# Linear recurrence, softmax attention and routed experts over four sequences

A Trainium2 kernel in raw Bass, and a series of changes to it. Each change is traced through the code, then its result is given.

Each engine runs its own instruction stream inside `nc.Block()`, and semaphores alone order the engines. A loop over four batches normalises, runs the recurrence with `tensor_tensor_scan`, projects queries, keys and values, and sends high and low parts of queries and keys through DRAM into `qpack` and `kpack`, which have two slots. Sixteen quads of four heads follow: the tensor engine writes row scores into banks 0 to 3 (the opening sixteen pairs into banks 4 to 7) for the vector engine's `maxima`, and column scores into banks 4 to 6 for the scalar engine's `exps`, then weighs values into bank 7 (`PV_BANK`). Positions counted by `row_full`, `row_free`, `col_full` and `col_free` release the score banks, `o_saved` releases bank 7, and `pv_done` releases the eight entries of `prob`. Eight blocks of 512 tokens then pass through eight experts, and SP stores each finished block.

## The inputs

The reference program's inputs, by name, type and shape:

~~~text
L0_attn_u: float32 [4, 1024, 128]
L0_attn_nu_log: float32 [64]
L0_attn_theta_log: float32 [64]
L0_attn_gamma_log: float32 [64]
L0_attn_B_re: float32 [64, 128]
L0_attn_B_im: float32 [64, 128]
L0_attn_C_re: float32 [128, 64]
L0_attn_C_im: float32 [128, 64]
L0_attn_D: float32 [128, 128]
L0_ffn_ln1_w: float32 [128]
L0_ffn_ln2_w: float32 [128]
L0_ffn_wq: float32 [128, 128]
L0_ffn_wk: float32 [128, 128]
L0_ffn_wv: float32 [128, 128]
L0_ffn_wo: float32 [128, 128]
L0_ffn_gate_w: float32 [8, 128]
L0_ffn_w1: float32 [8, 256, 128]
L0_ffn_w2: float32 [8, 128, 256]
L0_ffn_w3: float32 [8, 256, 128]
~~~

## The kernel

This version passes the check below. Parts that the changes do not touch are left out, as marked.

~~~python
from contextlib import ExitStack
import numpy as np
import concourse.bass as bass
from concourse import mybir
F32 = mybir.dt.float32
BF16 = mybir.dt.bfloat16
F32R = mybir.dt.float32r
I32 = mybir.dt.int32
U32 = mybir.dt.uint32
ALU = mybir.AluOpType
ACT = mybir.ActivationFunctionType
AX_X = mybir.AxisListType.X
P = 128
B, L, H = 4, 1024, 128
NS = 64
NH, HD = 16, 8
NE, INTER = 8, 256
TILES = L // P
HQ = 4
NQ = NH // HQ
QUADS = B * NQ
HALF = 512
PARTS = 2
CROSS = PARTS * PARTS * HD
ROWS = CROSS + PARTS
ODD = 64
VW = 32
BLOCKS = B * L // HALF
IC = INTER // P
EPS = 1e-5
ROUND = 1.5 * 2.0 ** 23
TWO_PI = (6.28125, 0.0019350051879882812, 3.0199159819567e-07)
def rsqrt_seed(eng, step, v, y, t):
    step(eng.tensor_scalar(t.bitcast(I32), v.bitcast(I32), 1, None, ALU.logical_shift_right))
    step(eng.tensor_scalar(y.bitcast(I32), t.bitcast(I32), -1.0, float(0x5F3759DF), ALU.mult, ALU.add))
def rsqrt_newton(eng, step, v, y, t):
    step(eng.scalar_tensor_tensor(t, y, -0.5, y, ALU.mult, ALU.mult))
    step(eng.tensor_tensor(t, t, v, ALU.mult))
    step(eng.scalar_tensor_tensor(y, t, 1.5, y, ALU.add, ALU.mult))
def rsqrt_steps(eng, step, v, y, t):
    rsqrt_seed(eng, step, v, y, t)
    for _ in range(3):
        rsqrt_newton(eng, step, v, y, t)
def build_program(nc, x, nu2, theta2, gamma_row, b_pack, b_swap, c_re_t, c_im_t, d_t, ln1, ln2,
                  wq_t, wk_t, wv_t, wo_t, gate_t, w1_t, w3_t, w2_t, out):
    nc.disable_value_cache = True
    ctx = ExitStack()
    with ctx:
        def sb(name, shape, dt=F32):
            return ctx.enter_context(nc.sbuf_tensor(name, shape, dt))
        def sem(name):
            return ctx.enter_context(nc.semaphore(name))
        q_parts = nc.dram_tensor("q_parts", [QUADS * PARTS * HD, HQ * L], F32).ap()
        k_parts = nc.dram_tensor("k_parts", [QUADS * PARTS * HD, HQ * L], F32).ap()
        ps = ctx.enter_context(nc.psum_tensor("ps", [P, 8, 512], F32))
        with nc.sbuf_tensor("split_parts", [P, 4, B * L], F32R) as split_parts:
            w13_hi, w13_lo, h_hi, h_lo = (split_parts[:, i, :] for i in range(4))
        ws = sb("ws", [P, 4, L])
        wk4 = sb("wk4", [P, 4, L])
        vall = sb("vall", [P, QUADS, TILES, HQ * HD])
        w13 = sb("w13", [P, 2, NE, INTER])
        xacc = sb("xacc", [P, B * TILES, H])
        zres = sb("zres", [P, B * TILES, H])
        att = sb("att", [P, QUADS, TILES, HQ * HD])
        wB = sb("wB", [P, 2, P])
        wC = sb("wC", [P, 2, H])
# ... lines 67 to 142 left out
        h_sum, h_ready, h_acc = sem("h_sum"), sem("h_ready"), sem("h_acc")
        w_split, hi_split = sem("w_split"), sem("hi_split")
        h_kept, e2_in, e2_out = sem("h_kept"), sem("e2_in"), sem("e2_out")
        routed = sem("routed")
        up_done, gate_done, hid_done, down_done, added = (
            sem("up_done"), sem("gate_done"), sem("hid_done"), sem("down_done"), sem("added"))
        stored = sem("stored")
        def bank(i, n=1):
            return ps[:, i:i + n, :].rearrange("p a n -> p (a n)")
        block = ctx.enter_context(nc.Block())
        UNITS = 2 * TILES * HQ
        JOB = UNITS // 2
        PAIRS = UNITS // 2
        RING = 8
        START = 3
        TURN = 5
        LEAD = 24
        PACK = 16 * (2 * PARTS + 2 * PARTS * PARTS + 2 * PARTS * PARTS)
        ROW_ITEMS = PAIRS + 2
        COL_ITEMS = UNITS + 2
        ROW_SKEW = LEAD - 1
        PV_BANK = 7
        def row_pos(g, i, opening=False):
            return ROW_SKEW + 2 * g + i + (1 if g >= 3 or opening else 0) + (1 if g >= 11 else 0)
        O_LATE, O_OWN = ROW_SKEW + 6, ROW_SKEW + 23
        def pair_pos(p, opening=False):
            if p < LEAD:
                return p if opening else row_pos(4 + p // 2, p % 2) - ROW_ITEMS
            return row_pos((p - LEAD) // 2, (p - LEAD) % 2, opening and p < PAIRS - 2)
        def col_pos(v, last=False):
            return 1 + v + (1 if v >= 4 * (TURN + 1) else 0) + (1 if v >= JOB + 4 * (TURN + 1) and not last else 0)
        M_OWN, M_NEXT = col_pos(4 * (TURN + 1)) - 1, col_pos(JOB + 4 * (TURN + 1)) - 1
        LAST_ROWS = (QUADS - 1) * ROW_ITEMS
        O_LAST = LAST_ROWS + pair_pos(PAIRS - 1) + 1
        LAST_COLS = (QUADS - 1) * COL_ITEMS
        def row_banks(pos):
            return 2 * (pos % 2)
        def col_bank(pos):
            return 4 + pos % 3
        AT_A, AT_O, AT_H, AT_G, AT_R = 0, 1, 8, 10, 12
        LAST_A, LAST_O, LAST_H, LAST_G, LAST_R = 8, 9, 12, 13, 15
        FIRST_BANKS, BANKS = (2, 3), (6, 7)
        FINAL_BANK = 5
        scale = float(np.float32(1.0) / np.sqrt(np.float32(HD)))
        @block.sync
        def _(sp):
            for b in range(B):
                sp.dma_start(xacc[:, b * TILES:(b + 1) * TILES, :],
                             x[b].rearrange("(t p) h -> p t h", p=P)).then_inc(x_in, 16)
            for dst, src in ((w13[:, 0], w1_t), (w13[:, 1], w3_t), (w2[:, :], w2_t)):
                sp.dma_start(dst, src).then_inc(wl_in, 16)
            def save_parts(b):
                for part, (ready, first) in enumerate(((hi_ready, 1), (lo_ready, 3))):
                    for w, dram in enumerate((q_parts, k_parts)):
                        sp.wait_ge(ready, b * 2 + (w + first))
                        for j in range(NQ):
                            row = (j * PARTS + part) * HD
                            sp.dma_start(
                                dram[bass.ds(b * (NQ * PARTS * HD) + row, HD), :]
                                .rearrange("d (h l) -> (d h) l", h=HQ),
                                qk2[32 * j:32 * j + 32, w, part, :].bitcast(F32)).then_inc(parts_out, 16)
            def load_k(n, slot):
                for par in range(2):
                    for g in range(PARTS):
                        r = par * ODD + g * PARTS * HD
                        sp.dma_start(
                            kpack[r:r + PARTS * HD, slot, :, :].bitcast(F32),
                            k_parts[bass.ds(n * (PARTS * HD), PARTS * HD), :]
                            .rearrange("r (a b l) -> r a b l", b=2, l=L)[:, :, par, :]).then_inc(pack_in[slot], 16)
            def load_q(n, slot, half):
                for par in range(2):
                    for g in range(PARTS):
                        for o in range(PARTS):
                            r = par * ODD + (g * PARTS + o) * HD
                            sp.dma_start(
                                qpack[r:r + HD, slot, half, :, :].bitcast(F32),
                                q_parts[bass.ds(n * (PARTS * HD) + g * HD, HD), :]
                                .rearrange("r (a b l) -> r a b l", b=2, l=L)[:, :, par, half * HALF:(half + 1) * HALF]
                            ).then_inc(pack_in[slot], 16)
            def place_maxima(slot, half):
                for par in range(2):
                    r = par * ODD + CROSS
                    sp.dma_start(
                        qpack[r:r + PARTS, slot, half, :, :].rearrange("p a q -> p (a q)").bitcast(F32),
                        mtr[16 * par:16 * par + 16, :]).then_inc(m_placed, 16)
            BATCH_PARTS = 16 * 2 * PARTS * NQ
            with sp.Fori(0, B - 1) as b:
                save_parts(b)
            sp.wait_ge(parts_out, (B - 1) * BATCH_PARTS)
            for n in range(2):
                load_k(n, n)
                load_q(n, n, 0)
                load_q(n, n, 1)
            save_parts(B - 1)
            sp.wait_ge(col_free, 1)
            place_maxima(0, 0)
            sp.wait_ge(parts_out, B * BATCH_PARTS)
            with sp.Fori(0, QUADS // 2 - 1) as i:
                for slot in range(2):
                    base = i * (2 * COL_ITEMS) + slot * COL_ITEMS
                    n = 2 * i + (2 + slot)
                    sp.wait_ge(col_free, base + (M_OWN + 1))
                    place_maxima(slot, 1)
                    sp.wait_ge(col_full, base + (col_pos(JOB - 1) + 1))
                    load_q(n, slot, 0)
                    sp.wait_ge(col_free, base + (M_NEXT + 1))
                    place_maxima(1 - slot, 0)
                    sp.wait_ge(col_full, base + (col_pos(UNITS - 1) + 1))
                    load_k(n, slot)
                    load_q(n, slot, 1)
            sp.wait_ge(col_free, LAST_COLS - COL_ITEMS + (M_OWN + 1))
            place_maxima(0, 1)
            sp.wait_ge(col_free, LAST_COLS - COL_ITEMS + (M_NEXT + 1))
            place_maxima(1, 0)
            sp.wait_ge(col_free, LAST_COLS + (M_OWN + 1))
            place_maxima(1, 1)
            with sp.Fori(0, BLOCKS) as t:
                sp.wait_ge(added, t * NE + (NE + 2))
                sp.dma_start(out[bass.ds(t * HALF, HALF), :].rearrange("(t p) h -> p t h", p=P),
                             xacc[:, bass.ds(t * 4, 4), :]).then_inc(stored, 16)
            sp.wait_ge(stored, 16 * BLOCKS)
        @block.gpsimd
        def _(gp):
# ... lines 266 to 271 left out
            def clear_maxima(slot):
                for par in range(2):
                    r = par * ODD + CROSS
                    gp.memset(qpack[r:r + PARTS, slot, :, :, :].bitcast(F32), 0.0).then_inc(q_clear, 1)
            gp.wait_ge(consts, 3)
            for par in range(2):
                r = par * ODD + CROSS
                gp.memset(kpack[r:r + PARTS, :, :, :].bitcast(F32), 1.0).then_inc(pads, 1)
            clear_maxima(0)
            clear_maxima(1)
# ... lines 282 to 284 left out
            gp.wait_ge(pads, 3)
            gp.memset(vpad[:, :, :, :, HD:HD + 1], 1.0).then_inc(pads, 1)
            def fill_values(n, slot):
                gp.tensor_copy(vpad[:, slot, :, :, 0:HD],
                               vall[:, bass.ds(n, 1), :, :].rearrange("p a t (h d) -> p (a t) h d", h=HQ)
                               ).then_inc(vpad_in, 1)
            def split(hi, lo, whole, n, done):
                gp.tensor_copy(hi, whole).then_inc(hi_split, 1)
                gp.wait_ge(hi_split, n + 1)
                gp.tensor_tensor(lo, whole, hi.bitcast(F32), ALU.subtract).then_inc(done, 1)
            def normalise(dst, src, mean, rstd, n, done, by):
                gp.tensor_tensor(dst, src, mean.to_broadcast([P, TILES, H]), ALU.subtract).then_inc(centred, 1)
                gp.wait_ge(centred, n + 1)
                gp.tensor_tensor(dst, dst, rstd.to_broadcast([P, TILES, H]), ALU.mult).then_inc(done, by)
            def tiles(buf, b):
                return buf[:, bass.ds(b * TILES, TILES), :]
            def keep_z(b, n):
                gp.wait_ge(a_ready, b * TILES + TILES)
                normalise(tiles(zres, b), tiles(xacc, b), mv[:, :, 0:1], small[:, 1, 0:TILES].unsqueeze(2),
                          n, z_kept, 1)
            with gp.Fori(0, B - 1) as b:
                gp.wait_ge(u_turned, b + 1)
                normalise(u_nat.rearrange("p (t h) -> p t h", t=TILES), tiles(xacc, b + 1),
                          tiles(mvx, b + 1)[:, :, 0:1], rx[:, 1, bass.ds(b * TILES + TILES, TILES)].unsqueeze(2),
                          2 * b, u_ready, TILES)
                keep_z(b, 2 * b + 1)
            keep_z(B - 1, 2 * B - 2)
            gp.wait_ge(v_saved, B)
            gp.wait_ge(pads, 4)
            fill_values(0, 0)
            fill_values(1, 1)
            gp.wait_ge(lo_ready, 2 * B + 2)
            gp.wait_ge(wl_in, 16 * 3)
            split(w13_hi, w13_lo, flat13, 0, w_split)
            with gp.Fori(0, QUADS // 2 - 1) as i:
                for slot in range(2):
                    gp.wait_ge(col_full, i * (2 * COL_ITEMS) + (slot * COL_ITEMS + col_pos(UNITS - 1) + 1))
                    gp.wait_ge(vpad_in, 2 * i + (2 + slot))
                    gp.wait_ge(w_split, 1)
                    gp.sem_inc(passed, 1)
                    clear_maxima(slot)
                    gp.wait_ge(q_clear, 4 * i + (2 * slot + 6))
                    gp.wait_ge(pv_done, i * (2 * UNITS) + ((slot + 1) * UNITS + RING))
                    fill_values(2 * i + (2 + slot), slot)
            gp.wait_ge(vpad_in, QUADS)
            gp.wait_ge(w_split, 1)
            def front(t):
                n0 = (t // 2) * NQ
                q0 = (t % 2) * 4
                for j in range(NQ):
                    gp.tensor_copy(
                        a_stage.rearrange("p (t j c) -> p t j c", t=4, j=NQ)[:, :, j, :],
# ... lines 337 to 342 left out
                split(h_hi[:, bass.ds(t * HALF, HALF)], h_lo[:, bass.ds(t * HALF, HALF)], h_T, t + 1, h_kept)
            gp.wait_ge(row_free, NQ * ROW_ITEMS + (O_LATE + 1))
            front(0)
            gp.wait_ge(row_free, O_LAST + 2)
# ... lines 347 to 349 left out
        def _(act):
# ... lines 351 to 373 left out
            def save_u(b):
                act.wait_ge(u_turned, b + 1)
                act.activation(u_T, bank(0, 2), ACT.Copy).then_inc(uT_saved, 1)
            def act_batch(b, has_next, first=False):
                if has_next:
                    save_u(b + 1)
                act.wait_ge(a_turned, b + 1)
                act.activation(a_T, bank(0, 2), ACT.Copy, scale=ln1c[:, 0:1]).then_inc(aT_saved, 1)
                if not first:
                    act.wait_ge(parts_out, b * (16 * 2 * PARTS * NQ))
                for w in range(2):
                    act.wait_ge(qk_done, b * 2 + (w + 1))
                    act.activation(qk2[:, w, 0, :], bank(2 + 2 * w, 2), ACT.Copy,
                                   scale=(scale, 1.0)[w]).then_inc(hi_ready, 1)
                act.wait_ge(v_done, b + 1)
                for half in range(2):
                    for j in range(NQ):
                        ins = act.activation(
                            vall[:, bass.ds(b * NQ + j, 1), half * 4:half * 4 + 4, :].rearrange("p a t c -> p (a t) c"),
                            ps[:, half, :].rearrange("p (t c) -> p t c", t=4)[:, :, 32 * j:32 * j + 32], ACT.Copy)
                ins.then_inc(v_saved, 1)
            save_u(0)
            act_batch(0, True, first=True)
            with act.Fori(1, B - 1) as b:
                act_batch(b, True)
            act_batch(B - 1, False)
            def copy_maxima(base, pos):
                act.wait_ge(col_full, base + (pos + 1))
                act.activation(mtr[:, :], ps[0:HQ * 4 * PARTS, col_bank(pos), 0:P], ACT.Copy).then_inc(col_free, 1)
            def exps(v0, v1, base, units, last=False):
                for v in range(v0, v1):
                    pos = col_pos(v, last)
                    act.wait_ge(col_full, base + (pos + 1))
                    act.wait_ge(pv_done, units + (v + 1))
                    act.activation(prob[:, v % RING, :], bank(col_bank(pos)), ACT.Exp).then_inc(col_free, 1)
            def save_o(units, half):
                act.wait_ge(pv_done, units + ((half + 1) * JOB + RING))
                act.activation(oT[:, :], bank(PV_BANK), ACT.Copy).then_inc(o_saved, 1)
            def save_aT(t, banks=BANKS):
                act.wait_ge(f_pe, t * 4 + 1)
                act.activation(a_T3, bank(banks[0]), ACT.Copy).then_inc(f_act, 1)
            def save_hT(t, banks=BANKS):
                act.wait_ge(f_pe, t * 4 + 3)
                act.activation(h_T, bank(banks[0]), ACT.Copy, scale=ln2c[:, 0:1]).then_inc(f_act, 1)
            def second_weight(t):
                act.wait_ge(e2_in, t + 1)
                act.activation(wsel[:, :, 1], wsel[:, :, 0], ACT.Exp).then_inc(e2_out, 1)
            def act_quad(i, slot, last):
                units = i * (2 * UNITS) + slot * UNITS
                base = i * (2 * COL_ITEMS) + slot * COL_ITEMS
                exps(4 * START, 4 * (TURN + 1), base, units)
                copy_maxima(base, M_OWN)
                if last:
                    exps(4 * (TURN + 1), 4 * (LAST_A + 1), base, units, True)
                    save_o(units, 0)
                    save_aT(0, FIRST_BANKS)
                    exps(4 * (LAST_A + 1), 4 * (LAST_H + 1), base, units, True)
                    save_hT(0, FIRST_BANKS)
                    exps(4 * (LAST_H + 1), 4 * LAST_R, base, units, True)
                    second_weight(0)
                    exps(4 * LAST_R, UNITS, base, units, True)
                    save_o(units, 1)
                else:
                    exps(4 * (TURN + 1), JOB + 4, base, units)
                    save_o(units, 0)
                    exps(JOB + 4, JOB + 4 * (TURN + 1), base, units)
                    copy_maxima(base, M_NEXT)
                    exps(JOB + 4 * (TURN + 1), UNITS, base, units)
                    exps(0, 4, base + COL_ITEMS, units + UNITS)
                    save_o(units, 1)
                    exps(4, 4 * START, base + COL_ITEMS, units + UNITS)
            copy_maxima(0, 0)
            exps(0, 4 * START, 0, 0)
            with act.Fori(0, QUADS // 2 - 1) as i:
                act_quad(i, 0, False)
                act_quad(i, 1, False)
            act_quad(QUADS // 2 - 1, 0, False)
            act_quad(QUADS // 2 - 1, 1, True)
            def gates(t, has_next):
                for u in range(NE * IC):
                    act.wait_ge(up_done, t * (2 * NE * IC) + (2 * u + 1))
                    act.activation(gact[:, u % 4, :], bank(u % 2), ACT.Silu).then_inc(gate_done, 1)
                    if has_next and u == AT_A:
                        save_aT(t + 1)
                    if has_next and u == AT_H:
                        save_hT(t + 1)
                    if has_next and u == AT_R:
                        second_weight(t + 1)
            gates(0, True)
            with act.Fori(1, BLOCKS - 1) as t:
                gates(t, True)
            gates(BLOCKS - 1, False)
        @block.vector
        def _(dve):
            count = [0]
            def chain(base):
                def step(ins):
                    ins.then_inc(dve_self, 1)
                    count[0] += 1
                    dve.wait_ge(dve_self, base + count[0])
                return step
            def tile(buf, b, t):
                return buf[:, bass.ds(b * TILES + t, 1), :].rearrange("p a h -> p (a h)")
# ... lines 477 to 535 left out
            PER_BATCH = 19
            def states(step, b):
                dve.wait_ge(bu_done, b + 1)
                dve.tensor_tensor(bu_back, bank(2, 2), cos_t[:, :], ALU.mult)
                step(dve.tensor_tensor(state_back, bank(4, 2), sgn_sin[:, :], ALU.mult))
                dve.sem_inc(bu_read, 1)
                step(dve.tensor_tensor(bu_back, bu_back, state_back, ALU.add))
                step(dve.tensor_tensor_scan(state_back, lam[:, 0:1].to_broadcast([P, L]), bu_back, 0.0, ALU.mult, ALU.add))
                dve.tensor_tensor(x_cos, state_back, cos_t[:, :], ALU.mult).then_inc(z_ready, 1)
                dve.tensor_tensor(x_sin, state_back, sin_t[:, :], ALU.mult).then_inc(z_ready, 1)
# ... lines 546 to 564 left out
            def split_qk(b):
                for w in range(2):
                    dve.wait_ge(hi_ready, b * 2 + (w + 1))
                    dve.scalar_tensor_tensor(qk2[:, w, 1, :], bank(2 + 2 * w, 2), (scale, 1.0)[w],
                                             qk2[:, w, 0, :].bitcast(F32), ALU.mult,
                                             ALU.subtract).then_inc(lo_ready, 1)
            def maxima(p0, p1, base, opening=False):
                for p in range(p0, p1):
                    pos = pair_pos(p, opening)
                    half, pair, qt, kh = p // 16, p % 16 // 8, p % 8 // 2, p % 2
                    first = (6 - 2 * (p % 2)) if opening and p < 16 else row_banks(pos)
                    dve.wait_ge(row_full, base + (pos + 1))
                    dve.tensor_reduce(smax[:, half, :, pair, qt, kh], ps[:, first:first + 2, :], AX_X,
                                      ALU.max).then_inc(row_free, 1)
            PER_FIRST = 3
            step = chain(0)
            states(step, 0)
            assert count[0] == start + PER_FIRST, count[0] - start
            with dve.Fori(0, B - 1) as b:
                count[0] = 0
                step = chain(b * PER_BATCH + (start + PER_FIRST))
                norm_a(step, b)
                states(step, b + 1)
                split_qk(b)
                dve.wait_ge(z_kept, b + 1)
                assert count[0] == PER_BATCH, count[0]
            count[0] = start + PER_FIRST + (B - 1) * PER_BATCH
            norm_a(chain(0), B - 1)
# ... lines 593 to 596 left out
            dve.sem_inc(added, 2)
            def split_maxima(half, last_pair, before):
                dve.wait_ge(row_free, last_pair)
                dve.tensor_reduce(nmax[:, :, :, :], smax[:, half, :, :, :, :], AX_X, ALU.max,
# ... lines 601 to 604 left out
                dve.tensor_tensor(mpart[:, :, 1, :, :].bitcast(F32R), nmax[:, :, :, :], mpart[:, :, 0, :, :],
                                  ALU.subtract).then_inc(m_split, 1)
            def finish_o(quad, half, full, o_bank, before):
                dve.wait_ge(row_full, full)
                o = bank(o_bank).rearrange("p (g c) -> p g c", c=VW)
                dve.reciprocal(rden[:, :], o[:, :, HD]).then_inc(dve_self, 1)
                dve.wait_ge(dve_self, before + 1)
                dve.tensor_tensor(
                    att[:, bass.ds(quad, 1), half * 4:half * 4 + 4, :].rearrange("p a t (h d) -> p (a t h) d", h=HQ),
                    o[:, :, 0:HD], rden[:, :].unsqueeze(2).to_broadcast([P, 4 * HQ, HD]), ALU.mult).then_inc(row_free, 1)
            PER_BLOCK = 22
            ms, r, tmp = small[:, 5, 0:4], small[:, 6, 0:4], small[:, 7, 0:4]
            def four(a):
                return a.rearrange("p (t h) -> p t h", t=4)
# ... lines 619 to 661 left out
            def first_front(before):
                count[0] = 0
                step = chain(before)
                add_attention(step, 0, FIRST_BANKS)
                mean_square(step)
                rsqrt_steps(dve, step, ms, r, tmp)
                norm_h(step)
                two_largest(step, 0, FIRST_BANKS)
                weights(step, 0)
                assert count[0] == PER_BLOCK, count[0]
            PER_QUAD = 6
# ... lines 673 to 676 left out
            def dve_quad(i, slot, last):
                base = i * (2 * ROW_ITEMS) + slot * ROW_ITEMS
                quad = 2 * i + slot
                own = i * (2 * PER_QUAD) + (slot * PER_QUAD + start)
                following = base + ROW_ITEMS
                maxima(PAIRS - 2, PAIRS, base)
                split_maxima(1, base + (pair_pos(PAIRS - 1) + 1), own)
                if not last:
                    maxima(0, 14, following)
                    finish_o(quad, 0, base + (O_OWN + 1), row_banks(O_OWN), own + 2)
                    maxima(14, 16, following)
                    split_maxima(0, following + (pair_pos(15) + 1), own + 3)
                    maxima(16, PAIRS - 2, following)
                    finish_o(quad, 1, following + (O_LATE + 1), row_banks(O_LATE), own + 5)
                else:
                    finish_o(quad, 0, O_LAST + 1, row_banks(O_LAST), own + 2)
                    first_front(own + 3)
                    finish_o(quad, 1, O_LAST + 2, FINAL_BANK, own + (3 + PER_BLOCK))
            with dve.Fori(0, QUADS // 2 - 1) as i:
                dve_quad(i, 0, False)
                dve_quad(i, 1, False)
            dve_quad(QUADS // 2 - 1, 0, False)
            dve_quad(QUADS // 2 - 1, 1, True)
            start += PER_QUAD * QUADS - 2
            def experts(t, has_next, first=False):
                count[0] = 0
                step = chain(t * PER_BLOCK + (start + PER_BLOCK))
                dve.wait_ge(h_acc, t + 1)
                dve.wait_ge(routed, t + 1)
                def add_expert(e):
                    row = t * 4 + (0 if e >= 0 else -4)
                    dve.wait_ge(down_done, t * NE + (e + 1))
                    dve.wait_ge(added, t * NE + (e + 2))
                    for k in range(4):
                        xt = xacc[:, bass.ds(row + k, 1), :].rearrange("p a h -> p (a h)")
                        ins = dve.scalar_tensor_tensor(
                            xt, ps[:, 4 + e % 2, k * H:(k + 1) * H],
                            route[:, bass.ds(row + k, 1), e % NE:e % NE + 1].rearrange("p a e -> p (a e)"),
                            xt, ALU.mult, ALU.add)
                    ins.then_inc(added, 1)
                for u in range(NE * IC):
                    dve.wait_ge(gate_done, t * (NE * IC) + (u + 1))
                    dve.wait_ge(up_done, t * (2 * NE * IC) + (2 * u + 2))
                    dve.tensor_tensor(hid[:, u % 4, :], bank(2 + u % 2), gact[:, u % 4, :], ALU.mult).then_inc(hid_done, 1)
                    if u % IC == 0 and (u // IC >= 2 or not first):
                        add_expert(u // IC - 2)
                    if not has_next:
                        continue
                    if u == AT_O + 1:
                        add_attention(step, t + 1)
                    if u == AT_O + 2:
                        mean_square(step)
                        rsqrt_seed(dve, step, ms, r, tmp)
                    if AT_O + 3 <= u <= AT_O + 5:
                        rsqrt_newton(dve, step, ms, r, tmp)
                    if u == AT_O + 5:
                        norm_h(step)
                    if u == AT_G + 1:
                        two_largest(step, t + 1)
                    if u == AT_R + 2:
                        weights(step, t + 1)
                if not has_next:
                    add_expert(NE - 2)
                    add_expert(NE - 1)
                assert not has_next or count[0] == PER_BLOCK, count[0]
            experts(0, True, first=True)
            with dve.Fori(1, BLOCKS - 1) as t:
                experts(t, True)
            experts(BLOCKS - 1, False)
        @block.tensor
        def _(pe):
            pe.sem_inc(pv_done, RING)
            pe.wait_ge(consts, 3)
            pe.wait_ge(w_in, 16 * 15)
            pe.wait_ge(b_scaled, 4)
            def first_half(b, first=False):
                pe.wait_ge(u_ready, b * TILES + TILES)
                for t in range(TILES):
                    ins = pe.transpose(bank(0, 2)[:, t * P:(t + 1) * P], u_nat[:, t * H:(t + 1) * H], ident[:, :])
                ins.then_inc(u_turned, 1)
                pe.wait_ge(uT_saved, b + 1)
                if not first:
                    pe.wait_ge(lo_ready, b * 2)
                for i in range(2):
                    for half in range(2):
                        ins = pe.matmul(bank(2 + 2 * i + half), wB[:, i, :], u_T[:, half * 512:(half + 1) * 512],
                                        start=True, stop=True)
                ins.then_inc(bu_done, 1)
            def product_y(b):
                pe.wait_ge(z_ready, b * 2 + 2)
                for t in range(TILES):
                    c = slice(t * P, (t + 1) * P)
                    o = bank(6, 2)[:, c]
                    for k, (lhs, rhs) in enumerate(((x_cos, wC[:, 0, :]), (x_sin, wC[:, 1, :]), (u_T, wD[:, :]))):
                        ins = pe.matmul(o, lhs[:, c], rhs, start=(k == 0 and t % 4 == 0), stop=(k == 2),
                                        skip_group_check=True)
                ins.then_inc(y_done, 1)
            def score_rows(p, slot, base, opening=False):
                pos = pair_pos(p, opening)
                half, pair, qt, kh = p // 16, p % 16 // 8, p % 8 // 2, p % 2
                first = (6 - 2 * (p % 2)) if opening and p < 16 else row_banks(pos)
                if not opening or p >= 2:
                    pe.wait_ge(row_free, base + (pos - 1))
                for par in range(2):
                    r = par * ODD
                    ins = pe.matmul(bank(first + par), qpack[r:r + ROWS, slot, half, pair, qt * P:(qt + 1) * P],
                                    kpack[r:r + ROWS, slot, pair, kh * HALF:(kh + 1) * HALF], start=True, stop=True)
                ins.then_inc(row_full, 1)
            def second_half(b, has_next):
                if has_next:
                    first_half(b + 1)
                pe.wait_ge(a_ready, b * TILES + TILES)
                for t in range(TILES):
                    ins = pe.transpose(bank(0, 2)[:, t * P:(t + 1) * P], a_nat[:, t * H:(t + 1) * H], ident[:, :])
                ins.then_inc(a_turned, 1)
                pe.wait_ge(aT_saved, b + 1)
                if has_next:
                    pe.wait_ge(bu_read, b + 2)
                for i, w in enumerate((wq, wk)):
                    for half in range(2):
                        ins = pe.matmul(bank(2 + 2 * i + half), w[:, :], a_T[:, half * 512:(half + 1) * 512],
                                        start=True, stop=True)
                    ins.then_inc(qk_done, 1)
                if has_next:
                    product_y(b + 1)
                for t in range(TILES):
                    c = slice(t * P, (t + 1) * P)
                    ins = pe.matmul(bank(0, 2)[:, c], a_T[:, c], wv[:, :], start=(t % 4 == 0), stop=True,
                                    skip_group_check=True)
                ins.then_inc(v_done, 1)
                if has_next:
                    pe.wait_ge(v_saved, b + 1)
            first_half(0, first=True)
            product_y(0)
            with pe.Fori(0, B - 1) as b:
                second_half(b, True)
            second_half(B - 1, False)
            def score_cols(v0, v1, slot, base, last):
                for v in range(v0, v1):
                    half, kt, head = v // JOB, v % JOB // HQ, v % HQ
                    pos = col_pos(v, last)
                    r = head % 2 * ODD
                    if not isinstance(base, int) or base + pos >= 3:
                        pe.wait_ge(col_free, base + (pos - 2))
                    pe.matmul(bank(col_bank(pos)), kpack[r:r + ROWS, slot, head // 2, kt * P:(kt + 1) * P],
                              qpack[r:r + ROWS, slot, half, head // 2, :],
                              start=True, stop=True).then_inc(col_full, 1)
            def weigh_values(g, slot, base, last=False):
                pe.wait_ge(col_free, base + (col_pos(4 * g + 3, last) + 1))
                for head in range(HQ):
                    v = 4 * g + head
                    kt = g % TILES
                    pe.matmul(ps[32 * head:32 * head + VW, PV_BANK, :], vpad[:, slot, kt, head, :],
                              prob[:, v % RING, :],
                              start=(kt == 0), stop=(kt == TILES - 1), skip_group_check=True).then_inc(pv_done, 1)
# ... lines 832 to 838 left out
            def turn_o(job, row_item, o_bank):
                pe.wait_ge(o_saved, job + 1)
                pe.wait_ge(row_free, row_item - 1)
                for t in range(4):
                    ins = pe.transpose(ps[:, o_bank, t * P:(t + 1) * P], oT[:, t * P:(t + 1) * P], ident[:, :])
                ins.then_inc(row_full, 1)
            def turn_attention(t, banks=BANKS):
                pe.wait_ge(att_st, t * NQ + NQ)
                for k in range(4):
                    ins = pe.transpose(ps[:, banks[0], k * P:(k + 1) * P], a_stage[:, k * P:(k + 1) * P], ident[:, :])
                ins.then_inc(f_pe, 1)
# ... lines 850 to 866 left out
            def group(g, i, slot, has_next, i_next, opening=False):
                cols = i * (2 * COL_ITEMS) + slot * COL_ITEMS
                lines = i * (2 * ROW_ITEMS) + slot * ROW_ITEMS
                job = 4 * i + 2 * slot
                quad = 2 * i + slot
                if g % 8 == 0:
                    pe.wait_ge(m_placed, 32 * job + 32 * (g // 8 + 1))
                if has_next and g == 4:
                    pe.wait_ge(pack_in[1 - slot], PACK * (i_next + 1))
                    pe.wait_ge(q_clear, 2 * quad + 4)
                def rows(k):
                    if g < 4:
                        score_rows(LEAD + 2 * g + k, slot, lines, opening)
                    elif has_next:
                        score_rows(2 * g - 8 + k, 1 - slot, lines + ROW_ITEMS)
                rows(0)
                score_cols(4 * g, 4 * g + 2, slot, cols, not has_next)
                if g == 0:
                    if not opening:
                        weigh_values(15, 1 - slot, cols - COL_ITEMS)
                else:
                    if g == 1:
                        pe.wait_ge(vpad_in, quad + 1)
                    if g % 8 == 1 and not (opening and g == 1):
                        pe.wait_ge(o_saved, job + g // 8)
                    weigh_values(g - 1, slot, cols, not has_next)
                rows(1)
                score_cols(4 * g + 2, 4 * g + 4, slot, cols, not has_next)
                if g == 2 and not opening:
                    turn_o(job - 1, lines + O_LATE, row_banks(O_LATE))
                if g == 10:
                    if has_next:
                        turn_o(job, lines + O_OWN, row_banks(O_OWN))
                    else:
                        turn_o(job, O_LAST, row_banks(O_LAST))
                if g == TURN:
                    turn_maxima(job + 1, cols, M_OWN)
                if g == 8 + TURN and has_next:
                    turn_maxima(job + 2, cols, M_NEXT)
                if not has_next:
                    if g == LAST_A:
                        pe.wait_ge(row_free, O_LAST)
                        turn_attention(0, FIRST_BANKS)
                    if g == LAST_O:
                        project(0, FIRST_BANKS)
                    if g == LAST_H:
                        turn_h(0, FIRST_BANKS)
                    if g == LAST_G:
                        logits(0, FIRST_BANKS)
            def pe_quad(i, slot, last=False):
# ... lines 917 to 922 left out
                else:
                    for g in range(START):
                        group(g, nxt, 1 - slot, True, nxt + (1 - slot))
            pe.wait_ge(pack_in[0], PACK)
            pe.wait_ge(q_clear, 2)
            pe.wait_ge(pads, 4)
            pe.wait_ge(lo_ready, 2 * B + 2)
            for p in range(16):
                score_rows(p, 0, 0, opening=True)
            turn_maxima(0, 0, 0)
            pe.wait_ge(v_saved, B)
            for p in range(16, LEAD):
                score_rows(p, 0, 0, opening=True)
            for g in range(START):
                group(g, 0, 0, True, 0, opening=True)
            with pe.Fori(0, QUADS // 2 - 1) as i:
                pe_quad(i, 0)
                pe_quad(i, 1)
            pe_quad(QUADS // 2 - 1, 0)
            pe_quad(QUADS // 2 - 1, 1, last=True)
            def experts(t, has_next, first=False):
                pe.wait_ge(h_kept, t + 1)
                def down(u):
                    e, c = u // IC, u % IC
                    pe.wait_ge(hid_done, t * (NE * IC) + (u + 1 + 2))
                    if c == 0:
                        pe.wait_ge(added, t * NE + (e + 1))
                    for k in range(4):
                        ins = pe.matmul(ps[:, 4 + e % 2, k * H:(k + 1) * H], hid[:, u % 4, k * P:(k + 1) * P],
                                        w2[:, e % NE, c, :], start=(c == 0 and k == 0), stop=(c == IC - 1),
                                        skip_group_check=True)
                    if c == IC - 1:
                        ins.then_inc(down_done, 1)
                for u in range(NE * IC):
                    e, c = u // IC, u % IC
                    pe.wait_ge(hid_done, t * (NE * IC) + (u + 1))
                    for j in range(2):
                        c0 = (j * NE + e) * INTER + c * P
                        for k, (w, h) in enumerate(((w13_hi, h_hi), (w13_hi, h_lo), (w13_lo, h_hi))):
                            ins = pe.matmul(bank(2 * j + u % 2), w[:, c0:c0 + P],
                                            h[:, bass.ds(t * HALF, HALF)],
                                            start=(k == 0), stop=(k == 2))
                        ins.then_inc(up_done, 1)
                    if u >= 2 or not first:
                        down(u - 2)
                    if has_next:
                        if u == AT_A:
                            turn_attention(t + 1)
                        if u == AT_O:
                            project(t + 1)
                        if u == AT_H:
                            turn_h(t + 1)
                        if u == AT_G:
                            logits(t + 1)
                if not has_next:
                    down(NE * IC - 2)
                    down(NE * IC - 1)
# ... lines 980 to 986 left out
_OUT = ((B * L, H), "float32")
def kernel(**inputs):
# ... lines 989 to 1008 left out
    args = [nc.dram_tensor(n, a.shape, mybir.dt.from_np(a.dtype), kind="ExternalInput").ap() for n, a in arrays.items()]
    args.append(nc.dram_tensor("out", _OUT[0], mybir.dt.from_np(np.dtype(_OUT[1])), kind="ExternalOutput").ap())
# ... lines 1011 to 1014 left out
~~~

## The check

Each version is built for the chip and then run in the instruction-level simulator with its race detector on. The run must end, and the outputs must be finite and agree with the reference within bounds. A version can fail by a data race (a PSUM bank conflict among them), a semaphore race, a deadlock, NaN or inf, wrong values, a read of memory that it has not written, or a refusal by the build. The simulator fills memory that was never written with NaN and refuses most reads of bytes that still belong to an earlier tile.

## Change 1, to the kernel above

~~~diff
--- before.py
+++ after.py
@@ -50,8 +50,8 @@
             return ctx.enter_context(nc.sbuf_tensor(name, shape, dt))
         def sem(name):
             return ctx.enter_context(nc.semaphore(name))
-        q_parts = nc.dram_tensor("q_parts", [QUADS * PARTS * HD, HQ * L], F32).ap()
-        k_parts = nc.dram_tensor("k_parts", [QUADS * PARTS * HD, HQ * L], F32).ap()
+        q_parts = nc.dram_tensor("q_parts", [QUADS * CROSS, HQ * L], F32).ap()
+        k_parts = nc.dram_tensor("k_parts", [QUADS * CROSS, HQ * L], F32).ap()
         ps = ctx.enter_context(nc.psum_tensor("ps", [P, 8, 512], F32))
         with nc.sbuf_tensor("split_parts", [P, 4, B * L], F32R) as split_parts:
             w13_hi, w13_lo, h_hi, h_lo = (split_parts[:, i, :] for i in range(4))
@@ -157,7 +157,7 @@
         START = 3
         TURN = 5
         LEAD = 24
-        PACK = 16 * (2 * PARTS + 2 * PARTS * PARTS + 2 * PARTS * PARTS)
+        PACK = 16 * 6
         ROW_ITEMS = PAIRS + 2
         COL_ITEMS = UNITS + 2
         ROW_SKEW = LEAD - 1
@@ -196,29 +196,29 @@
                     for w, dram in enumerate((q_parts, k_parts)):
                         sp.wait_ge(ready, b * 2 + (w + first))
                         for j in range(NQ):
-                            row = (j * PARTS + part) * HD
-                            sp.dma_start(
-                                dram[bass.ds(b * (NQ * PARTS * HD) + row, HD), :]
-                                .rearrange("d (h l) -> (d h) l", h=HQ),
-                                qk2[32 * j:32 * j + 32, w, part, :].bitcast(F32)).then_inc(parts_out, 16)
+                            rows = dram[bass.ds(b * (NQ * CROSS) + j * CROSS, CROSS), :]
+                            if w == 0:
+                                both = rows.rearrange("(g o d) (h l) -> g (d h) o l", g=PARTS, o=PARTS, h=HQ)
+                            else:
+                                both = rows.rearrange("(o g d) (h l) -> g (d h) o l", g=PARTS, o=PARTS, h=HQ)
+                            sp.dma_start(both[part],
+                                         qk2[32 * j:32 * j + 32, w, part, :].bitcast(F32).unsqueeze(1)
+                                         .to_broadcast([32, PARTS, L])).then_inc(parts_out, 16)
             def load_k(n, slot):
                 for par in range(2):
-                    for g in range(PARTS):
-                        r = par * ODD + g * PARTS * HD
-                        sp.dma_start(
-                            kpack[r:r + PARTS * HD, slot, :, :].bitcast(F32),
-                            k_parts[bass.ds(n * (PARTS * HD), PARTS * HD), :]
-                            .rearrange("r (a b l) -> r a b l", b=2, l=L)[:, :, par, :]).then_inc(pack_in[slot], 16)
+                    r = par * ODD
+                    sp.dma_start(
+                        kpack[r:r + CROSS, slot, :, :].bitcast(F32),
+                        k_parts[bass.ds(n * CROSS, CROSS), :]
+                        .rearrange("r (a b l) -> r a b l", b=2, l=L)[:, :, par, :]).then_inc(pack_in[slot], 16)
             def load_q(n, slot, half):
                 for par in range(2):
-                    for g in range(PARTS):
-                        for o in range(PARTS):
-                            r = par * ODD + (g * PARTS + o) * HD
-                            sp.dma_start(
-                                qpack[r:r + HD, slot, half, :, :].bitcast(F32),
-                                q_parts[bass.ds(n * (PARTS * HD) + g * HD, HD), :]
-                                .rearrange("r (a b l) -> r a b l", b=2, l=L)[:, :, par, half * HALF:(half + 1) * HALF]
-                            ).then_inc(pack_in[slot], 16)
+                    r = par * ODD
+                    sp.dma_start(
+                        qpack[r:r + CROSS, slot, half, :, :].bitcast(F32),
+                        q_parts[bass.ds(n * CROSS, CROSS), :]
+                        .rearrange("r (a b l) -> r a b l", b=2, l=L)[:, :, par, half * HALF:(half + 1) * HALF]
+                    ).then_inc(pack_in[slot], 16)
             def place_maxima(slot, half):
                 for par in range(2):
                     r = par * ODD + CROSS
@@ -782,6 +782,10 @@
                     ins = pe.matmul(bank(first + par), qpack[r:r + ROWS, slot, half, pair, qt * P:(qt + 1) * P],
                                     kpack[r:r + ROWS, slot, pair, kh * HALF:(kh + 1) * HALF], start=True, stop=True)
                 ins.then_inc(row_full, 1)
+            def warm_up(n):
+                for _ in range(n):
+                    pe.matmul(bank(PV_BANK), qpack[0:ROWS, 0, 0, 0, 0:P], kpack[0:ROWS, 0, 0, 0:HALF],
+                              start=True, stop=True)
             def second_half(b, has_next):
                 if has_next:
                     first_half(b + 1)
@@ -879,8 +883,11 @@
                         score_rows(LEAD + 2 * g + k, slot, lines, opening)
                     elif has_next:
                         score_rows(2 * g - 8 + k, 1 - slot, lines + ROW_ITEMS)
+                score_cols(4 * g, 4 * g + 1, slot, cols, not has_next)
                 rows(0)
-                score_cols(4 * g, 4 * g + 2, slot, cols, not has_next)
+                score_cols(4 * g + 1, 4 * g + 3, slot, cols, not has_next)
+                rows(1)
+                score_cols(4 * g + 3, 4 * g + 4, slot, cols, not has_next)
                 if g == 0:
                     if not opening:
                         weigh_values(15, 1 - slot, cols - COL_ITEMS)
@@ -890,8 +897,6 @@
                     if g % 8 == 1 and not (opening and g == 1):
                         pe.wait_ge(o_saved, job + g // 8)
                     weigh_values(g - 1, slot, cols, not has_next)
-                rows(1)
-                score_cols(4 * g + 2, 4 * g + 4, slot, cols, not has_next)
                 if g == 2 and not opening:
                     turn_o(job - 1, lines + O_LATE, row_banks(O_LATE))
                 if g == 10:
@@ -933,6 +938,7 @@
             pe.wait_ge(v_saved, B)
             for p in range(16, LEAD):
                 score_rows(p, 0, 0, opening=True)
+                warm_up(4)
             for g in range(START):
                 group(g, 0, 0, True, 0, opening=True)
             with pe.Fori(0, QUADS // 2 - 1) as i:
~~~

The change stores each query and key part twice in DRAM, merges the pack loads, reorders score matmuls in `group`, and adds `warm_up` matmuls to the opening. Two things are to be checked: whether the rows of `qpack` that `warm_up` reads are ordered against the DMAs of `place_maxima(0, 0)`, and whether `PACK` equals what `load_k` and `load_q` add to `pack_in[slot]` per quad.

`place_maxima(0, 0)` writes `qpack[r:r + PARTS, slot, half, :, :]` with `r = par * ODD + CROSS`: rows 32, 33, 96 and 97 of slot 0, half 0. SP issues it after `sp.wait_ge(col_free, 1)`. That count comes from `copy_maxima(0, 0)`, which waits for `col_full` 1, the position of `turn_maxima(0, 0, 0)`. Matmuls complete in program order (the Trainium skill, "TensorE: Matmul & The Clock Gate"), so the sixteen `score_rows` ahead of `turn_maxima` are covered. Those for `p` from 16 to 23 read half 1.

`warm_up` reads `qpack[0:ROWS, 0, 0, 0, 0:P]`, which is half 0, and `ROWS` is 34. It stands after `turn_maxima` and carries no increment, so nothing that SP awaits ahead of this DMA covers its reads. The DMA can write rows 32 and 33 while a `warm_up` matmul reads them. This is a data race on `qpack`.

`load_k` issues 2 DMAs and `load_q` issues 2 for each of two halves. Six DMAs of 16 add 96 per quad, and `PACK = 16 * 6` is 96, so that place holds.

Verdict: it fails with a data race.

Result: the version failed with a data race.

~~~text
RaceCondition: Single-core race (core 0)
WRITE(qpack) without proper synchronization with prior op READ(qpack) which is PE instruction #269, but this WRITE is only synchronized with PE instructions through #257. The current op is SDMA packets on HWDGE queue of SP (qSPDynamicHW) engines 0,1 (#83 on engine 0).
Prior Instruction I-6543 :  PE Matmult out=[dt.float32@ps_set+3584:[[4096, 128], [1, 512]]] in=[dt.float32r@kpack_set:[[4096, 34], [1, 512]], dt.float32r@qpack_set:[[4096, 34], [1, 128]]] start_tensor_calc=True stop_tensor_calc=True tile_size=(64, 128) tile_position=(0, 0) 
[cut]
~~~

## Change 2, to the kernel above

~~~diff
--- before.py
+++ after.py
@@ -50,8 +50,8 @@
             return ctx.enter_context(nc.sbuf_tensor(name, shape, dt))
         def sem(name):
             return ctx.enter_context(nc.semaphore(name))
-        q_parts = nc.dram_tensor("q_parts", [QUADS * PARTS * HD, HQ * L], F32).ap()
-        k_parts = nc.dram_tensor("k_parts", [QUADS * PARTS * HD, HQ * L], F32).ap()
+        q_parts = nc.dram_tensor("q_parts", [QUADS * CROSS, HQ * L], F32).ap()
+        k_parts = nc.dram_tensor("k_parts", [QUADS * CROSS, HQ * L], F32).ap()
         ps = ctx.enter_context(nc.psum_tensor("ps", [P, 8, 512], F32))
         with nc.sbuf_tensor("split_parts", [P, 4, B * L], F32R) as split_parts:
             w13_hi, w13_lo, h_hi, h_lo = (split_parts[:, i, :] for i in range(4))
@@ -157,7 +157,7 @@
         START = 3
         TURN = 5
         LEAD = 24
-        PACK = 16 * (2 * PARTS + 2 * PARTS * PARTS + 2 * PARTS * PARTS)
+        PACK = 16 * 6
         ROW_ITEMS = PAIRS + 2
         COL_ITEMS = UNITS + 2
         ROW_SKEW = LEAD - 1
@@ -196,29 +196,29 @@
                     for w, dram in enumerate((q_parts, k_parts)):
                         sp.wait_ge(ready, b * 2 + (w + first))
                         for j in range(NQ):
-                            row = (j * PARTS + part) * HD
-                            sp.dma_start(
-                                dram[bass.ds(b * (NQ * PARTS * HD) + row, HD), :]
-                                .rearrange("d (h l) -> (d h) l", h=HQ),
-                                qk2[32 * j:32 * j + 32, w, part, :].bitcast(F32)).then_inc(parts_out, 16)
+                            rows = dram[bass.ds(b * (NQ * CROSS) + j * CROSS, CROSS), :]
+                            if w == 0:
+                                both = rows.rearrange("(g o d) (h l) -> g (d h) o l", g=PARTS, o=PARTS, h=HQ)
+                            else:
+                                both = rows.rearrange("(o g d) (h l) -> g (d h) o l", g=PARTS, o=PARTS, h=HQ)
+                            sp.dma_start(both[part],
+                                         qk2[32 * j:32 * j + 32, w, part, :].bitcast(F32).unsqueeze(1)
+                                         .to_broadcast([32, PARTS, L])).then_inc(parts_out, 16)
             def load_k(n, slot):
                 for par in range(2):
-                    for g in range(PARTS):
-                        r = par * ODD + g * PARTS * HD
-                        sp.dma_start(
-                            kpack[r:r + PARTS * HD, slot, :, :].bitcast(F32),
-                            k_parts[bass.ds(n * (PARTS * HD), PARTS * HD), :]
-                            .rearrange("r (a b l) -> r a b l", b=2, l=L)[:, :, par, :]).then_inc(pack_in[slot], 16)
+                    r = par * ODD
+                    sp.dma_start(
+                        kpack[r:r + CROSS, slot, :, :].bitcast(F32),
+                        k_parts[bass.ds(n * CROSS, CROSS), :]
+                        .rearrange("r (a b l) -> r a b l", b=2, l=L)[:, :, par, :]).then_inc(pack_in[slot], 16)
             def load_q(n, slot, half):
                 for par in range(2):
-                    for g in range(PARTS):
-                        for o in range(PARTS):
-                            r = par * ODD + (g * PARTS + o) * HD
-                            sp.dma_start(
-                                qpack[r:r + HD, slot, half, :, :].bitcast(F32),
-                                q_parts[bass.ds(n * (PARTS * HD) + g * HD, HD), :]
-                                .rearrange("r (a b l) -> r a b l", b=2, l=L)[:, :, par, half * HALF:(half + 1) * HALF]
-                            ).then_inc(pack_in[slot], 16)
+                    r = par * ODD
+                    sp.dma_start(
+                        qpack[r:r + CROSS, slot, half, :, :].bitcast(F32),
+                        q_parts[bass.ds(n * CROSS, CROSS), :]
+                        .rearrange("r (a b l) -> r a b l", b=2, l=L)[:, :, par, half * HALF:(half + 1) * HALF]
+                    ).then_inc(pack_in[slot], 16)
             def place_maxima(slot, half):
                 for par in range(2):
                     r = par * ODD + CROSS
@@ -879,8 +879,11 @@
                         score_rows(LEAD + 2 * g + k, slot, lines, opening)
                     elif has_next:
                         score_rows(2 * g - 8 + k, 1 - slot, lines + ROW_ITEMS)
+                score_cols(4 * g, 4 * g + 1, slot, cols, not has_next)
                 rows(0)
-                score_cols(4 * g, 4 * g + 2, slot, cols, not has_next)
+                score_cols(4 * g + 1, 4 * g + 3, slot, cols, not has_next)
+                rows(1)
+                score_cols(4 * g + 3, 4 * g + 4, slot, cols, not has_next)
                 if g == 0:
                     if not opening:
                         weigh_values(15, 1 - slot, cols - COL_ITEMS)
@@ -890,8 +893,6 @@
                     if g % 8 == 1 and not (opening and g == 1):
                         pe.wait_ge(o_saved, job + g // 8)
                     weigh_values(g - 1, slot, cols, not has_next)
-                rows(1)
-                score_cols(4 * g + 2, 4 * g + 4, slot, cols, not has_next)
                 if g == 2 and not opening:
                     turn_o(job - 1, lines + O_LATE, row_banks(O_LATE))
                 if g == 10:
~~~

The change stores each query and key part twice in DRAM, loads the packs with fewer DMAs, sets `PACK` to match, and reorders score matmuls in `group`. Two things are to be checked: whether the row order of `q_parts` and `k_parts` gives `qpack` and `kpack` the same pairing of parts, and whether the `col_free` and `row_free` waits ahead of `weigh_values` can all be met.

For queries a quad's 32 rows are viewed as `(g o d)`, and `both[part]` fixes `g`, so rows 0-15 hold part 0 twice and rows 16-31 part 1 twice. For keys `(o g d)` gives parts 0, 1, 0, 1 in blocks of 8. Both go straight to `r:r + CROSS`, so the blocks pair as (0,0), (0,1), (1,0), (1,1), each cross product once. Six load DMAs of 16 make 96, which is `PACK`.

In `group`, units `4g` to `4g+3` now precede `weigh_values(g - 1)`. Unit `4g+3` needs the position three back, unit `4g`, released. Its `exps` needs unit `4g-8` weighed, since `pv_done` starts at `RING` = 8, and `weigh_values(g - 2)` was issued one group earlier. `weigh_values(g - 1)` needs `exps` through unit `4g-1`, hence unit `4g-9`, weighed earlier still. The `save_o` ahead of units 36 and 4 needs `weigh_values(7)` and `(15)`, issued in groups 8 and 0. In the last quad `save_aT`, `save_hT` and `second_weight` stand ahead of units 36, 52 and 60, and the tensor engine's `turn_attention`, `turn_h` and `logits` for them are issued in groups 8, 12 and 13, before those units.

`rows(1)` needs the row position two back, released by `maxima`, or in group 11, and in group 3 of every quad but the first, by `finish_o` on a `turn_o` already issued. Every wait can be met.

Verdict: it passes the check.

Result: the version passed the check.

## Change 3, on top of change 2

~~~diff
--- before.py
+++ after.py
@@ -782,6 +782,10 @@
                     ins = pe.matmul(bank(first + par), qpack[r:r + ROWS, slot, half, pair, qt * P:(qt + 1) * P],
                                     kpack[r:r + ROWS, slot, pair, kh * HALF:(kh + 1) * HALF], start=True, stop=True)
                 ins.then_inc(row_full, 1)
+            def warm_up(n):
+                for _ in range(n):
+                    pe.matmul(bank(PV_BANK), qpack[0:CROSS, 0, 0, 0, 0:P], kpack[0:CROSS, 0, 0, 0:HALF],
+                              start=True, stop=True)
             def second_half(b, has_next):
                 if has_next:
                     first_half(b + 1)
@@ -934,6 +938,7 @@
             pe.wait_ge(v_saved, B)
             for p in range(16, LEAD):
                 score_rows(p, 0, 0, opening=True)
+                warm_up(4)
             for g in range(START):
                 group(g, 0, 0, True, 0, opening=True)
             with pe.Fori(0, QUADS // 2 - 1) as i:
~~~

The change adds four `warm_up` matmuls into `PV_BANK`, reading the first `CROSS` rows of `qpack` and `kpack`, after each opening `score_rows` from `p = 16`. Two things are to be checked: whether those rows are disjoint from the ones that `place_maxima(0, 0)` may be writing, and whether `maxima` has finished with `PV_BANK` before the first `warm_up` matmul.

`place_maxima(0, 0)` writes two rows from `par * ODD + CROSS`: 32 and 33, then 96 and 97. `warm_up` reads `qpack[0:CROSS, 0, 0, 0, 0:P]` and `kpack[0:CROSS, 0, 0, 0:HALF]`, rows 0 to 31, so the two share no partition. The loads of these rows are complete, because `pe.wait_ge(pack_in[0], PACK)` counts all 96 increments earlier on this engine. `load_q` next overwrites them once `col_full` is 34 and `load_k` once it is 67. Those counts come from `score_cols` matmuls behind `warm_up`, and matmuls complete in program order (the Trainium skill, "TensorE: Matmul & The Clock Gate").

Opening pairs below 16 write banks 6 and 7 when even, 4 and 5 when odd, so pair 14 is the last that `maxima` reads from `PV_BANK`. `score_rows(16, ...)` waits for `row_free` 15, the release of pairs 0 to 14, before the first `warm_up`. `weigh_values(0, ...)` then overwrites all four 32-partition strips of bank 7 with `start=(kt == 0)`. `save_o` first reads it at `pv_done` 40. `warm_up` increments nothing, so every count stays.

Verdict: it passes the check.

Result: the version passed the check.
